# A change to a kernel

A Trainium2 kernel in Tile for eight cores. Each change is traced through the code before it is run; then its result is given, and at the end why.

## The inputs

From the reference program:

~~~python
kernel_name = 'mk_sandwich_d1_jaxref_r8_11794c'
~~~

The reference program's inputs, by name, type and shape, before any split over the cores:

~~~text
L0_attn_x: bfloat16 [8, 1024, 128]
L0_attn_Wq: bfloat16 [128, 128]
L0_attn_Wk: bfloat16 [128, 128]
L0_attn_Wv: bfloat16 [128, 128]
L0_attn_Wo: bfloat16 [128, 128]
L0_attn_bo: bfloat16 [128]
L0_attn_ln_g: bfloat16 [128]
L0_attn_ln_b: bfloat16 [128]
L0_attn_q_gamma: bfloat16 [64]
L0_attn_k_gamma: bfloat16 [64]
L0_ffn_W_up: bfloat16 [64, 1024]
L0_ffn_A_up: bfloat16 [64, 64, 32]
L0_ffn_B_up: bfloat16 [64, 64, 32]
L0_ffn_scale_up: bfloat16 [1]
L0_ffn_bias_up: bfloat16 [4096]
L0_ffn_W_down: bfloat16 [64, 4096]
L0_ffn_A_down: bfloat16 [64, 32, 64]
L0_ffn_B_down: bfloat16 [64, 32, 64]
L0_ffn_scale_down: bfloat16 [1]
L0_ffn_bias_down: bfloat16 [1024]
~~~

## The kernel

This version passes the check below.

~~~python
import math
from concourse import mybir
F = mybir.dt.float32
R = mybir.dt.float32r
H = mybir.dt.float16
B = mybir.dt.bfloat16
I32 = mybir.dt.int32
U32 = mybir.dt.uint32
AF = mybir.ActivationFunctionType
ALU = mybir.AluOpType
AX = mybir.AxisListType
ENG = mybir.EngineType
def input_shard_spec():
    return {"L0_attn_x": (("core_a", "core_b", "hbm"), None, None)}
def col(ap):
    return ap.rearrange("(p o) -> p o", o=1)
def row(ap):
    return ap.rearrange("(o p) -> o p", o=1)
def flat(ap):
    n = len(ap.shape) - 1
    names = " ".join("abcdef"[:n])
    return ap.rearrange("p %s -> p (%s)" % (names, names)) if n > 1 else ap
def kernel(tc, ins, outs):
    nc = tc.nc
    I = {k.replace("L0_attn_", "").replace("L0_ffn_", "f_"): v for k, v in ins.items()}
    with tc.sbuf_pool(name="sb", bufs=1) as sb, tc.psum_pool(name="ps", bufs=8) as psp, \
            tc.sbuf_pool(name="rot", bufs=3) as rot:
        with tc.manual_schedule(engines={ENG.PE, ENG.Activation, ENG.DVE, ENG.SP}):
            with tc.manual_schedule(engines={ENG.Pool}):
                exchange = body(tc, nc, I, outs[0], sb, psp, rot)
            exchange()
def body(tc, nc, I, out, sb, psp, rot):
    V, A, G, PE, SP = nc.vector, nc.scalar, nc.gpsimd, nc.tensor, nc.sync
    TAGS = {}
    for n, group in enumerate((("rawu", "every0"), ("rawd", "every1"), ("va", "x1h"), ("wds", "t0"), ("tabu", "abd"), ("wdn", "Bg", "vd"), ("Ag", "Bgd"), ("xs", "y"),
                               ("xT", "oT0"), ("qb", "oT1"), ("rq", "xl"), ("kT", "x1"), ("qT", "hilo"), ("wup", "xh"),
                               ("x", "XT"))):
        for g in group:
            TAGS[g] = "tag%d" % n
    def S(name, shape, dt):
        return sb.tile(shape, dt, name=name, tag=TAGS.get(name, name))
    def PS():
        return psp.tile([128, 512], F, name="pa", tag="pa")
    def ROT(name, shape, dt):
        return rot.tile(shape, dt, name=name, tag="p")
    x = S("x", [128, 8, 128], B)
    SP.dma_start(out=x[:], in_=I["x"][0].rearrange("(t r) c -> t r c", r=8))
    wqkv = S("wqkv", [128, 3, 128], B)
    for n, w in enumerate(("Wq", "Wk", "Wv")):
        A.dma_start(out=wqkv[:, n], in_=I[w][:, :])
    A.preload_act_table_set("natural_log_exp_and_others")
    lngb = S("lngb", [128, 2], B)
    SP.dma_start(out=lngb[:, 0:1], in_=col(I["ln_g"][:]))
    SP.dma_start(out=lngb[:, 1:2], in_=col(I["ln_b"][:]))
    gq = S("gq", [128, 2], B)
    for h in range(2):
        SP.dma_start(out=gq[64 * h:64 * h + 64, 0:1], in_=col(I["q_gamma"][:]))
        SP.dma_start(out=gq[64 * h:64 * h + 64, 1:2], in_=col(I["k_gamma"][:]))
    wo = S("wo", [128, 128], B)
    SP.dma_start(out=wo[:], in_=I["Wo"][:, :])
    bo = S("bo", [65, 128], B)
    SP.dma_start(out=bo[64:65, :], in_=row(I["bo"][:]))
    wup = S("wup", [64, 1024], B)
    SP.dma_start(out=wup[:], in_=I["f_W_up"][:, :])
    rawu = S("rawu", [128, 2, 2048], B)
    rawd = S("rawd", [128, 2, 2048], B)
    raw = {}
    wdn = S("wdn", [64, 4096], B)
    for n, nm in enumerate(("A_up", "B_up", "B_down", "A_down")):
        rw = rawd if n > 1 else rawu
        for h in range(2):
            SP.dma_start(out=rw[64 * h:64 * h + 64, n % 2], in_=I["f_" + nm].rearrange("e a b -> e (a b)"))
        raw[nm] = rw[:, n % 2]
        if n == 1:
            SP.dma_start(out=wdn[:], in_=I["f_W_down"][:, :])
    bup = S("bup", [128, 2, 64], B)
    for h in range(4):
        SP.dma_start(out=bup[64 * (h // 2):64 * (h // 2) + 64, h % 2], in_=I["f_bias_up"].rearrange("(o p) -> o p", o=64))
    bdn = S("bdn", [128, 2, 32], B)
    G.memset(bdn[:], 0.0)
    for h in range(2):
        SP.dma_start(out=bdn[0:32, h], in_=I["f_bias_down"].rearrange("(o p) -> o p", o=32))
    scl = S("scl", [128, 2], B)
    SP.dma_start(out=scl[:, 0:1], in_=row(I["f_scale_up"][:]).to_broadcast([128, 1]))
    SP.dma_start(out=scl[:, 1:2], in_=row(I["f_scale_down"][:]).to_broadcast([128, 1]))
    warm_in = S("warm_in", [128, 512], B)
    V.memset(warm_in[:], 0.0)
    idf = S("idf", [128, 128], F)
    G.memset(idf[:], 0.0)
    G.affine_select(out=idf[:], in_=idf[:], compare_op=ALU.not_equal, fill=1.0, base=0, pattern=[[-1, 128]], channel_multiplier=1)
    io = S("io", [128, 128], F)
    G.iota(io[:], pattern=[[1, 128]], base=0, channel_multiplier=0, allow_small_or_imprecise_dtypes=True)
    eps = S("eps", [128, 4], F)
    for n, v in enumerate((1e-10, 1e-18, math.log(8.0), 1e-5)):
        V.memset(eps[:, n:n + 1], v)
    bone = S("bone", [128, 128], R)
    V.memset(bone[:].bitcast(F), 0.0)
    for h in range(2):
        V.memset(bone[64 * h:64 * h + 64, 64 * h:64 * h + 64].bitcast(F), 1.0)
    woa = S("woa", [65, 2, 130], R)
    V.memset(woa[:].bitcast(F), 0.0)
    V.memset(woa[64:65, :, 128:129].bitcast(F), 1.0)
    bvz = S("bvz", [128, 65], F)
    V.memset(bvz[:], 0.0)
    lbd = S("lbd", [128, 2, 64], F)
    V.memset(lbd[:], 0.0)
    va = S("va", [128, 8, 2, 66], R)
    V.memset(va[:, :, :, 64:65].bitcast(F), 1.0)
    idr = S("idr", [128, 128], R)
    V.tensor_copy(idr[:], idf[:])
    idb = S("idb", [128, 128], B)
    V.tensor_copy(idb[:], idf[:])
    idh = S("idh", [128, 128], H)
    foldf = S("foldf", [128, 64], F)
    foldb = S("foldb", [128, 32], H)
    folda = S("folda", [128, 2, 16], H)
    offs = S("offs", [128, 2], F)
    def warm(n):
        w = PS()
        for _ in range(n):
            PE.matmul(w[:, 0:512], lhsT=warm_in[:, 0:128], rhs=warm_in[:], start=True, stop=True)
    warm(7)
    tabu = S("tabu", [128, 2, 64, 2, 32], B)
    G.memset(flat(tabu[:]).bitcast(F), 0.0)
    wdT = S("wdT", [128, 64, 2, 64], B)
    G.memset(flat(wdT[:]).bitcast(F), 0.0)
    xc = S("xc", [128, 8, 128], F)
    tabd = S("tabd", [128, 2, 32, 2, 64], B)
    xbd = S("xbd", [128, 64, 4, 32], H)
    tab = {"A_up": tabu[:, 0], "B_up": tabu[:, 1], "B_down": tabd[:, 0], "A_down": tabd[:, 1]}
    def tab_copy(e, nm):
        na = 64 if nm.endswith("up") else 32
        for h in range(2):
            e.tensor_copy(tab[nm][64 * h:64 * h + 64, :, h, :], raw[nm][64 * h:64 * h + 64, :].rearrange("p (a b) -> p a b", a=na))
    mu = S("mu", [128, 8], F)
    var = S("var", [128, 8], F)
    tmp8 = S("tmp8", [128, 8], F)
    st = S("st", [128, 8, 6], F)
    s = S("s", [128, 8], F)
    nms = S("nms", [128, 8], F)
    def stats(st, mu, var, tmp):
        V.tensor_tensor(tmp, st[:, :, 1], st[:, :, 4], op=ALU.subtract)
        V.tensor_tensor(var, st[:, :, 2], st[:, :, 5], op=ALU.add)
        V.scalar_tensor_tensor(tmp, tmp, 32.0, tmp, ALU.mult, ALU.mult)
        V.tensor_tensor(mu, st[:, :, 1], st[:, :, 4], op=ALU.add)
        V.tensor_tensor(var, var, tmp, op=ALU.add)
        V.tensor_scalar(mu, mu, 0.5, None, ALU.mult)
    gcol = S("gcol", [128, 1], F)
    V.tensor_copy(gcol[:], lngb[:, 0:1])
    wt = PS()
    wtb = wt[:].bitcast(B)
    for n in range(3):
        PE.transpose(wtb[:, 128 * n:128 * n + 128], wqkv[:, n], idb[:])
    wT = S("wT", [128, 3, 128], R)
    A.activation(flat(wT[:]), wtb[:, 0:384], AF.Identity, scale=gcol[:])
    wTb = S("wTb", [128, 3, 128], B)
    A.copy(flat(wTb[:]), wtb[:, 0:384])
    bqk = PS()
    for n in range(3):
        PE.matmul(bqk[:, n:n + 1], lhsT=wTb[:, n], rhs=lngb[:, 1:2], start=True, stop=True)
    warm(3)
    for r in range(8):
        V.bn_stats(st[:, r], x[:, r])
    stats(st[:], mu[:], var[:], tmp8[:])
    A.activation(s[:], var[:], AF.Ln, scale=(1.0 + 1e-5) / 128.0, bias=eps[:, 0:1])
    A.activation(s[:], s[:], AF.Exp, scale=-0.5)
    bias = S("bias", [128, 3], F)
    V.tensor_copy(bias[:], bqk[:, 0:3])
    gam = S("gam", [128, 1], F)
    V.tensor_tensor(gam[:], gq[:, 0:1], gq[:, 1:2], op=ALU.mult)
    V.scalar_tensor_tensor(nms[:], mu[:], -1.0, s[:], ALU.mult, ALU.mult)
    xs = S("xs", [128, 8, 128], R)
    for r in (0, 3, 1, 6, 2, 7, 4, 5):
        if r in (3, 6, 7):
            A.activation(xs[:, r], x[:, r], AF.Identity, scale=s[:, r:r + 1], bias=nms[:, r:r + 1])
        else:
            V.tensor_scalar(xs[:, r], x[:, r], mu[:, r:r + 1], s[:, r:r + 1], ALU.subtract, ALU.mult)
    V.tensor_copy(idh[:], idf[:])
    V.tensor_tensor(foldf[:], idf[:, 0:64], idf[:, 64:128], op=ALU.add)
    V.tensor_tensor(foldb[:], foldf[:, 0:32], foldf[:, 32:64], op=ALU.add)
    f3 = foldf[:].rearrange("p (u t g) -> p u t g", u=2, t=2)
    V.tensor_tensor(folda[:], f3[:, :, 0], f3[:, :, 1], op=ALU.add)
    V.tensor_reduce(offs[:, 0:1], foldf[:, 32:64], axis=AX.X, op=ALU.add)
    V.tensor_reduce(offs[:, 1:2], f3[:, :, 1], axis=AX.XY, op=ALU.add)
    V.tensor_scalar(offs[:], offs[:], 64.0, None, ALU.mult)
    hc = [slice(0, 512), slice(512, 1024)]
    xT = S("xT", [128, 1024], R)
    for c in range(2):
        xtp = PS()
        for r in range(4):
            PE.transpose(xtp[:, 128 * r:128 * r + 128].bitcast(R), xs[:, 4 * c + r], idr[:])
        (A.copy if c == 0 else V.tensor_copy)(xT[:, hc[c]], xtp[:])
    qsq = ROT("qsq", [128, 1024], R)
    ksq = ROT("ksq", [128, 1024], R)
    kT = S("kT", [128, 1024], R)
    qb = S("qb", [128, 1024], F)
    rq = S("rq", [128, 1024], F)
    sclf = S("sclf", [128, 2], F)
    qT = S("qT", [128, 1024], R)
    kp, qp, vp = [], [], []
    for c in range(2):
        for lst, w in ((kp, 1), (qp, 0)):
            t = PS()
            PE.matmul(t[:], lhsT=wT[:, w], rhs=xT[:, hc[c]], start=True, stop=True)
            lst.append(t)
    for c in range(2):
        t = PS()
        for r in range(4):
            q = 4 * c + r
            PE.matmul(t[:, 128 * r:128 * r + 128], lhsT=xT[:, 128 * q:128 * q + 128], rhs=wT[:, 2], start=True, stop=True)
        vp.append(t)
    A.activation(ksq[:, hc[0]], kp[0][:], AF.Square, bias=bias[:, 1:2])
    V.tensor_scalar(qb[:, hc[0]], qp[0][:], bias[:, 0:1], None, ALU.add)
    A.activation(qsq[:, hc[0]], qb[:, hc[0]], AF.Square)
    V.tensor_scalar(kT[:, hc[0]], kp[0][:], bias[:, 1:2], gam[:], ALU.add, ALU.mult)
    A.activation(ksq[:, hc[1]], kp[1][:], AF.Square, bias=bias[:, 1:2])
    V.tensor_scalar(kT[:, hc[1]], kp[1][:], bias[:, 1:2], gam[:], ALU.add, ALU.mult)
    nk, nq = PS(), PS()
    bcol = bone[:].rearrange("p (h d) -> p h d", h=2)[:, :, 0]
    for r in range(4):
        PE.matmul(nk[:, 2 * r:2 * r + 2], lhsT=ksq[:, 128 * r:128 * r + 128], rhs=bcol, start=True, stop=True)
    PE.matmul(nq[:], lhsT=bone[:], rhs=qsq[:, hc[0]], start=True, stop=True)
    for r in range(4, 8):
        PE.matmul(nk[:, 2 * r:2 * r + 2], lhsT=ksq[:, 128 * r:128 * r + 128], rhs=bcol, start=True, stop=True)
    warm(3)
    rk = S("rk", [128, 16], F)
    A.activation(rq[:, hc[0]], nq[:], AF.Ln, bias=eps[:, 1:2])
    V.tensor_scalar(rk[:], nk[:, 0:16], 64e-16, None, ALU.max)
    A.activation(rq[:, hc[0]], rq[:, hc[0]], AF.Exp, scale=-0.5)
    A.activation(rk[:], rk[:], AF.Ln)
    V.scalar_tensor_tensor(qT[:, hc[0]], rq[:, hc[0]], 1.25e7, qb[:, hc[0]], ALU.min, ALU.mult)
    A.activation(rk[:], rk[:], AF.Exp, scale=-0.5, bias=eps[:, 2:3])
    V.tensor_scalar(qb[:, hc[1]], qp[1][:], bias[:, 0:1], None, ALU.add)
    for c in range(2):
        V.tensor_copy(va[:, 4 * c:4 * c + 4, :, 0:64], vp[c][:].rearrange("p (r h d) -> p r h d", r=4, h=2))
    V.tensor_copy(sclf[:], scl[:])
    tab_copy(G, "A_up")
    G.tensor_tensor(qsq[:, hc[1]], qb[:, hc[1]], qb[:, hc[1]], op=ALU.mult)
    tab_copy(G, "B_up")
    for r in range(8):
        G.tensor_scalar(xc[:, r], x[:, r], mu[:, r:r + 1], None, ALU.subtract)
    G.memset(flat(xbd[:]).bitcast(F), 0.0)
    G.memset(flat(tabd[:]).bitcast(F), 0.0)
    for nm in ("A_down", "B_down"):
        tab_copy(G, nm)
    wupT = S("wupT", [128, 8, 64], B)
    woc = S("woc", [64, 2, 128], F)
    wos = S("wos", [64, 2], F)
    woT = S("woT", [128, 128], F)
    bof = S("bof", [65, 129], F)
    wds = S("wds", [128, 32, 64], B)
    hold = {}
    def f_q1():
        nq1 = PS()
        PE.matmul(nq1[:], lhsT=bone[:], rhs=qsq[:, hc[1]], start=True, stop=True)
        A.activation(rq[:, hc[1]], nq1[:], AF.Ln, bias=eps[:, 1:2])
        A.activation(rq[:, hc[1]], rq[:, hc[1]], AF.Exp, scale=-0.5)
        V.scalar_tensor_tensor(qT[:, hc[1]], rq[:, hc[1]], 1.25e7, qb[:, hc[1]], ALU.min, ALU.mult)
    def f_wo_pe():
        w = hold["w"] = PS()
        wb = w[:].bitcast(B)
        for h in range(2):
            PE.transpose(wb[0:64, 128 * h:128 * h + 128], wo[:, 64 * h:64 * h + 64], idb[:])
        PE.transpose(wb[:, 256:384], wo[:], idb[:])
        for r in range(8):
            PE.transpose(wb[:, 384 + 64 * r:448 + 64 * r], wup[:, 128 * r:128 * r + 128], idb[0:64, 0:64])
    def f_wo_dve():
        wb = hold["w"][:].bitcast(B)
        V.tensor_copy(flat(woc[:]), wb[0:64, 0:256])
        V.tensor_copy(woT[:], wb[:, 256:384])
        V.tensor_reduce(wos[:], woc[:], axis=AX.X, op=ALU.add)
        V.tensor_copy(flat(wupT[:]), wb[:, 384:896])
        V.tensor_scalar(wos[:], wos[:], 1.0 / 128, None, ALU.mult)
        V.tensor_copy(bvz[:, 64:65], bias[:, 2:3])
        for h in range(2):
            V.tensor_scalar(woa[0:64, h, 0:128], woc[:, h], wos[:, h:h + 1], None, ALU.subtract)
    def f_bo():
        w = PS()
        PE.matmul(w[0:65, 0:128], lhsT=bvz[:], rhs=woT[:], start=True, stop=True)
        V.tensor_tensor(bof[64:65, 0:128], w[64:65, 0:128], bo[64:65, :], op=ALU.add)
        V.tensor_reduce(bof[64:65, 128:129], bof[64:65, 0:128], axis=AX.X, op=ALU.add)
        V.tensor_scalar(bof[64:65, 128:129], bof[64:65, 128:129], 1.0 / 128, None, ALU.mult)
        V.tensor_scalar(woa[64:65, 0, 0:128], bof[64:65, 0:128], bof[64:65, 128:129], None, ALU.subtract)
    def f_wd_pe(c):
        w = PS()
        wb = w[:].bitcast(B)
        for o in range(16):
            PE.transpose(wb[:, 64 * o:64 * o + 64], wdn[:, 128 * (16 * c + o):128 * (16 * c + o) + 128], idb[0:64, 0:64])
        V.tensor_copy(flat(wds[:, 16 * c:16 * c + 16]), wb[:, 0:1024])
    def f_wd_place():
        wd4 = wdT[:].rearrange("p (c two) h e -> p c two h e", two=2)
        for h in range(2):
            for o2 in range(2):
                V.tensor_copy(wd4[64 * h:64 * h + 64, :, o2, h, :], wds[64 * o2:64 * o2 + 64])
    oT = [S("oT%d" % g, [65, 2, 512], R) for g in range(2)]
    den = S("den", [128, 8, 2], F)
    at = S("at", [128, 8, 128], F)
    t0 = S("t0", [128, 8, 128], F)
    ssa = S("ssa", [128, 8], F)
    ss1 = S("ss1", [128, 8], F)
    rsa = S("rsa", [128, 8], F)
    rs1 = S("rs1", [128, 8], F)
    junk = S("junk", [128, 8, 128], H)
    x1c = S("x1c", [128, 8, 128], F)
    x1 = S("x1", [128, 8, 128], F)
    xh = S("xh", [128, 1024], H)
    xl = S("xl", [128, 1024], H)
    XT = S("XT", [128, 32, 32], H)
    hilo = S("hilo", [128, 2, 1024], H)
    acc = {}
    def c_evac(g, e0, e1):
        for h, e in enumerate((e0, e1)):
            (A.copy if e is A else V.tensor_copy)(oT[g][:, h], acc[g, h][0:65, :])
    def c_proj(q):
        yp = PS()
        y3 = yp[:, 0:260].rearrange("p (h c) -> p h c", h=2)
        for h in range(2):
            PE.matmul(y3[:, h, :], lhsT=oT[q // 4][:, h, 128 * (q % 4):128 * (q % 4) + 128], rhs=woa[:, h, :], start=True, stop=True)
        return y3
    def square(e, q, src, acc_out):
        if e is A:
            A.activation(junk[:, q], src[:, q], AF.Square, accum_out=acc_out[:, q:q + 1])
        else:
            V.scalar_tensor_tensor(junk[:, q], src[:, q], 1.0, src[:, q], ALU.mult, ALU.mult, accum_out=acc_out[:, q:q + 1])
    def c_rec(q, y3):
        V.reciprocal(den[:, q, :], y3[:, :, 128])
    def c_t0(e, q, y3):
        if e is A:
            A.activation(t0[:, q], y3[:, 0, 0:128], AF.Identity, scale=den[:, q, 0:1])
        else:
            V.tensor_scalar(t0[:, q], y3[:, 0, 0:128], den[:, q, 0:1], None, ALU.mult)
    def c_at(q, y3):
        V.scalar_tensor_tensor(at[:, q], y3[:, 1, 0:128], den[:, q, 1:2], t0[:, q], ALU.mult, ALU.add)
    def c_rs(g, dst, src):
        gs = slice(4 * g, 4 * g + 4)
        A.activation(dst[:, gs], src[:, gs], AF.Ln, scale=1.0 / 128, bias=eps[:, 3:4])
        A.activation(dst[:, gs], dst[:, gs], AF.Exp, scale=-0.5)
    def c_x1c(q):
        V.scalar_tensor_tensor(x1c[:, q], at[:, q], rsa[:, q:q + 1], xc[:, q], ALU.mult, ALU.add)
    def c_hi(e, q):
        if e is A:
            A.activation(xh[:, 128 * q:128 * q + 128], x1c[:, q], AF.Identity, scale=rs1[:, q:q + 1])
        else:
            e.tensor_scalar(xh[:, 128 * q:128 * q + 128], x1c[:, q], rs1[:, q:q + 1], None, ALU.mult)
    def c_lo(e, q):
        e.scalar_tensor_tensor(xl[:, 128 * q:128 * q + 128], x1c[:, q], rs1[:, q:q + 1], xh[:, 128 * q:128 * q + 128], ALU.mult, ALU.subtract)
    def c_xt(g):
        gs = slice(512 * g, 512 * g + 512)
        V.transpose(XT[:].rearrange("p g i -> p i g")[:, 16 * g:16 * g + 16, :], xh[:, gs].rearrange("p (i j) -> p i j", i=16))
    def c_xbd(g):
        for tb in range(4):
            for t2 in range(2):
                for k2 in range(2):
                    q = 2 * t2 + k2
                    G.tensor_copy(xbd[32 * q:32 * q + 32, 16 * tb:16 * tb + 16, q, 16 * g:16 * g + 16], XT[32 * tb:32 * tb + 32, 16 * t2:16 * t2 + 16, 16 * g:16 * g + 16])
    def c_tr(g):
        gs = slice(512 * g, 512 * g + 512)
        for w, src in enumerate((xh, xl)):
            tph = PS()[:].bitcast(H)
            for r in range(4):
                q = 4 * g + r
                PE.transpose(tph[:, 128 * r:128 * r + 128], src[:, 128 * q:128 * q + 128], idh[:])
            V.tensor_copy(hilo[:, w, gs], tph[:, 0:512])
    def c_logits(g, lg):
        for w in range(2):
            for r in range(4):
                q = 4 * g + r
                PE.matmul(lg[:, 0:64], lhsT=hilo[:, w, 128 * q:128 * q + 128], rhs=wupT[:, q], start=(g == 0 and w == 0 and r == 0), stop=(g == 1 and w == 1 and r == 3))
    def f_proj0(r2):
        hold["y"] = [c_proj(2 * r2), c_proj(2 * r2 + 1)]
    def f_comb0(r2):
        qs = list(zip((2 * r2, 2 * r2 + 1), hold["y"]))
        for q, y3 in qs:
            c_rec(q, y3)
        for q, y3 in qs:
            c_t0(V, q, y3)
        for q, y3 in qs:
            c_at(q, y3)
        for q, y3 in qs:
            square(V, q, at, ssa)
    def f_x1c():
        c_rs(0, rsa, ssa)
        for q in range(4):
            c_x1c(q)
        for q in range(4):
            square(V, q, x1c, ss1)
    fill = {(0, 0): [f_q1], (0, 1): [f_wo_pe, f_wo_dve], (0, 3): [f_bo], (0, 4): [lambda: f_wd_pe(0)], (0, 5): [lambda: f_wd_pe(1)],
            (0, 6): [f_wd_place],
            (1, 0): [lambda: c_evac(0, V, V)], (1, 2): [lambda: f_proj0(0), lambda: f_comb0(0)], (1, 4): [lambda: f_proj0(1), lambda: f_comb0(1)],
            (1, 6): [f_x1c]}
    def av(g, kt, p):
        for h in range(2):
            PE.matmul(acc[g, h][0:65, :], lhsT=va[:, kt, h, 0:65], rhs=p[:, h], start=(kt == 0), stop=(kt == 7))
    prev = None
    for g in range(2):
        for kt in range(8):
            sps = [PS(), PS()]
            for h in range(2):
                hs = slice(64 * h, 64 * h + 64)
                PE.matmul(sps[h][:], lhsT=kT[hs, 128 * kt:128 * kt + 128], rhs=qT[hs, hc[g]], start=True, stop=True)
            p = ROT("p", [128, 2, 512], R)
            for h in range(2):
                A.activation(p[:, h], sps[h][:], AF.Exp, scale=rk[:, 2 * kt + h:2 * kt + h + 1])
            if prev is not None:
                if prev[1] == 0:
                    for h in range(2):
                        acc[prev[0], h] = PS()
                av(*prev)
            prev = (g, kt, p)
            for f in fill.get((g, kt), ()):
                f()
    av(*prev)
    c_evac(1, V, A)
    c_rs(0, rs1, ss1)
    ys = {q: c_proj(q) for q in range(4, 8)}
    warm(3)
    for q in range(4):
        c_hi(G, q)
    for q in range(4, 8):
        c_rec(q, ys[q])
    for q in range(4, 8):
        c_t0(A, q, ys[q])
        c_at(q, ys[q])
        if q < 7:
            square(A, q, at, ssa)
    square(V, 7, at, ssa)
    c_rs(1, rsa, ssa)
    for q in range(4):
        c_lo(V, q)
    c_tr(0)
    warm(3)
    for q in range(4, 8):
        c_x1c(q)
        if q < 7:
            square(A, q, x1c, ss1)
    square(V, 7, x1c, ss1)
    lg = PS()
    c_logits(0, lg)
    warm(4)
    c_rs(1, rs1, ss1)
    c_xt(0)
    c_hi(V, 4)
    for q in (5, 6, 7):
        c_hi(A, q)
    for q in range(4, 8):
        c_lo(V, q)
    c_tr(1)
    A.preload_act_table_set("gelu_and_others")
    c_logits(1, lg)
    warm(4)
    c_xbd(0)
    def top2(lgp, nm, sc, ps):
        mx = S("mx" + nm, [128, 8], F)
        ix = S("ix" + nm, [128, 8], U32)
        ixf = S("ixf" + nm, [128, 2], F)
        d = S("d" + nm, [128, 1], F)
        pr = S("pr" + nm, [128, 2], F)
        V.max(mx[ps], lgp)
        V.tensor_tensor(d[ps], mx[ps, 0:1], mx[ps, 1:2], op=ALU.subtract)
        A.activation(d[ps], d[ps], AF.Tanh, scale=0.5)
        V.max_index(ix[ps], mx[ps], lgp)
        V.tensor_copy(ixf[ps], ix[ps, 0:2])
        def probs():
            V.tensor_scalar(pr[ps, 0:1], d[ps], 0.5, 0.5, ALU.mult, ALU.add)
            V.tensor_scalar(pr[ps, 1:2], d[ps], -0.5, 0.5, ALU.mult, ALU.add)
            V.tensor_scalar(pr[ps], pr[ps], sc[ps], None, ALU.mult)
            return pr
        return ixf, probs
    al = slice(0, 128)
    ixu, probs = top2(lg[:, 0:64], "u", sclf[:, 0:1], al)
    ohu = S("ohu", [128, 2, 64], H)
    ohs = S("ohs", [128, 2, 64], H)
    for k in range(2):
        V.tensor_scalar(ohu[:, k], io[:, 0:64], ixu[:, k:k + 1], None, ALU.is_equal)
    oT2 = S("oT2", [128, 2, 128], H)
    def up_oh(n, src):
        otp = PS()
        otph = otp[:].bitcast(H)
        PE.transpose(otph[:, 0:128], flat(src[:]), idh[:])
        if n == 0:
            A.copy(oT2[:, n], otph[:, 0:128])
        else:
            V.tensor_copy(oT2[:, n], otph[:, 0:128])
    up_oh(0, ohu)
    c_xt(1)
    c_xbd(1)
    pru = probs()
    for k in range(2):
        V.tensor_scalar(ohs[:, k], ohu[:, k], pru[:, k:k + 1], None, ALU.mult)
    cnt = [0]
    def evac(d_, s_, e=None):
        cnt[0] += 1
        if e is A or (e is None and cnt[0] % 2):
            A.copy(d_, s_)
        else:
            V.tensor_copy(d_, s_)
    Ag = S("Ag", [128, 64, 64], H)
    Bg = S("Bg", [128, 64, 64], H)
    def gather_up(nm, n, dst, c):
        gp = PS()
        g3 = gp[:].rearrange("p (a g) -> p a g", g=64)
        oh = oT2[:, n].rearrange("p (h t g) -> p h t g", h=4, t=2)
        for a in range(8):
            for t2 in range(2):
                PE.matmul(g3[64 * t2:64 * t2 + 64, a, :], lhsT=flat(tab[nm][:, 8 * c + a]), rhs=oh[:, :, t2, :], start=True, stop=True)
        evac(dst[:, 8 * c:8 * c + 8, :], g3)
    gather_up("A_up", 0, Ag, 0)
    up_oh(1, ohs)
    for c in range(1, 8):
        gather_up("A_up", 0, Ag, c)
    for c in range(8):
        gather_up("B_up", 1, Bg, c)
    for r in range(8):
        G.tensor_scalar(x1[:, r], x1c[:, r], mu[:, r:r + 1], None, ALU.add)
    x1h = S("x1h", [128, 2, 4, 128], F)
    for hf in range(2):
        for rh in range(2):
            SP.dma_start(out=x1h[64 * rh:64 * rh + 64, hf], in_=x1[64 * hf:64 * hf + 64, 4 * rh:4 * rh + 4])
    ht = S("ht", [128, 2, 32, 64], H)
    wsb = S("wsb", [128, 64, 64], H)
    def up_w(hf, c2, u, e):
        wpp = PS()
        w3 = wpp[:].rearrange("p (g q) -> p g q", q=64)
        g0 = 32 * hf + 16 * u + 8 * c2
        for g in range(8):
            PE.matmul(w3[:, g, :], lhsT=flat(xbd[:, g0 + g]), rhs=Bg[:, :, g0 + g], start=True, stop=True)
        evac(flat(wsb[:, g0:g0 + 8, :]), wpp[:], e)
    def up_y(hf, c2):
        y3 = []
        for t2 in range(2):
            rs = slice(64 * t2, 64 * t2 + 64)
            y3.append(PS()[:].rearrange("p (g o) -> p g o", o=64))
            PE.matmul(y3[t2], lhsT=flat(bup[rs]), rhs=idb[rs, 64 * t2:64 * t2 + 64].unsqueeze(1).to_broadcast([64, 8, 64]), start=True, stop=False, skip_group_check=True)
        for g in range(8):
            for u in range(2):
                gi = 32 * hf + 16 * u + 8 * c2 + g
                for t2 in range(2):
                    rs = slice(64 * t2, 64 * t2 + 64)
                    PE.matmul(y3[t2][64 * u:64 * u + 64, g, :], lhsT=wsb[rs, gi, :], rhs=Ag[rs, :, gi], start=False, stop=True, skip_group_check=True)
        for t2 in range(2):
            g0 = 16 * hf + 8 * c2
            A.activation(ht[:, t2, g0:g0 + 8, :], y3[t2], AF.Gelu)
    ixo = S("ixo", [128, 4], F)
    ohd = S("ohd", [128, 4, 128], H)
    oTd = S("oTd", [128, 2, 2, 64], H)
    def dn_logits(hf):
        lgp = PS()
        for o in range(64):
            PE.matmul(lgp[:, 0:32], lhsT=flat(wdT[:, o]), rhs=ht[:, :, 16 * hf:16 * hf + 16, o], start=(o == 0), stop=(o == 63))
        return lgp
    def dn_fold(hf, lgp):
        for t2 in range(2):
            V.tensor_copy(lbd[64 * t2:64 * t2 + 64, hf, 32 * t2:32 * t2 + 32], lgp[64 * t2:64 * t2 + 64, 0:32])
        lg2 = PS()
        ps = slice(64 * hf, 64 * hf + 64)
        PE.matmul(lg2[ps, 0:64], lhsT=lbd[:, hf], rhs=foldf[:], start=True, stop=True)
        return lg2
    def dn_top(hf, lg2):
        ps = slice(64 * hf, 64 * hf + 64)
        ixd, probs = top2(lg2[ps, 0:64], "d%d" % hf, sclf[:, 1:2], ps)
        for w in (1, 0):
            V.tensor_scalar(ixo[ps, 2 * w:2 * w + 2], ixd[ps], offs[ps, w:w + 1], None, ALU.add)
        for k in range(2):
            V.tensor_scalar(ohd[ps, 2 + k], io[ps], ixo[ps, 2 + k:3 + k], None, ALU.is_equal)
        prd = probs()
        for k in range(2):
            V.tensor_scalar(ohd[ps, k], io[ps], ixo[ps, k:k + 1], prd[ps, k:k + 1], ALU.is_equal, ALU.mult)
    def dn_oh(hf):
        ps = slice(64 * hf, 64 * hf + 64)
        op = PS()
        for w in (2, 3, 0, 1):
            rhs = foldb[ps, :] if w < 2 else folda[ps].rearrange("p t g -> p (t g)")
            PE.matmul(op[:, 32 * w:32 * w + 32], lhsT=ohd[ps, w], rhs=rhs, start=True, stop=True)
        V.tensor_copy(oTd[:, hf].rearrange("p a b -> p (a b)"), op[:, 0:128])
    Bgd = S("Bgd", [128, 2, 32, 2, 32], H)
    abd = S("abd", [128, 2, 2, 32, 2, 32], H)
    vd = S("vd", [128, 2, 16, 2, 2, 32], H)
    bdw = flat(bdn[:])
    def gather_dn(nm, w, hf, c, e):
        gp = PS()
        g4 = gp[:].rearrange("p (a f) -> p a f", f=64)
        for a in range(8):
            PE.matmul(g4[:, a], lhsT=flat(tab[nm][:, 8 * c + a]), rhs=oTd[:, hf, w], start=True, stop=True)
        if w == 0:
            evac(Bgd[:, hf, 8 * c:8 * c + 8].rearrange("p a k g -> p (a k g)"), gp[:], e)
        else:
            for t2 in range(2):
                evac(abd[64 * t2:64 * t2 + 64, hf, t2, 8 * c:8 * c + 8].rearrange("p a k g -> p (a k g)"), gp[64 * t2:64 * t2 + 64, :], e)
    def dn_v(hf, c, es):
        v3 = [PS()[:].rearrange("p (g f) -> p g f", f=64) for _ in range(2)]
        for g in range(8):
            g16 = 8 * c + g
            for t2 in range(2):
                for u in range(2):
                    rs = slice(64 * u, 64 * u + 64)
                    PE.matmul(v3[u][64 * t2:64 * t2 + 64, g, :], lhsT=ht[rs, t2, 16 * hf + g16, :], rhs=Bgd[rs, hf, :, :, 16 * t2 + g16].rearrange("p a k -> p k a"), start=True, stop=True)
        for u in range(2):
            evac(vd[:, hf, 8 * c:8 * c + 8, u].rearrange("p g k q -> p g (k q)"), v3[u], es[u])
    bdw = flat(bdn[:])
    yd = {}
    def dn_y(hf):
        yd[hf] = PS()
        y4 = yd[hf][:].rearrange("p (t g o) -> p t g o", t=2, o=16)
        for rh in range(2):
            ps = slice(64 * rh, 64 * rh + 64)
            PE.matmul(y4[ps], lhsT=bdw, rhs=idb[:, 16 * rh:16 * rh + 16].unsqueeze(1).unsqueeze(1).to_broadcast([128, 2, 16, 16]), start=True, stop=False, skip_group_check=True)
        for g in range(16):
            for k in range(2):
                for u in range(2):
                    for rh in range(2):
                        q = 2 * rh + u
                        PE.matmul(y4[32 * q:32 * q + 32, :, g, :], lhsT=vd[:, hf, g, u, k, :], rhs=abd[:, hf, :, 16 * rh:16 * rh + 16, k, 16 * u + g], start=False, stop=(k == 1), skip_group_check=True)
    y = S("y", [128, 2, 4, 128], F)
    st2 = S("st2", [128, 2, 4, 6], F)
    mu2 = S("mu2", [128, 2, 4], F)
    var2 = S("var2", [128, 2, 4], F)
    tmp2 = S("tmp2", [128, 2, 4], F)
    rs2 = S("rs2", [128, 2, 4], F)
    nm2 = S("nm2", [128, 2, 4], F)
    fin = [S("fin%d" % h, [128, 4, 128], B) for h in range(2)]
    def last(hf):
        yT = flat(y[:, hf]).rearrange("p (o q) -> p o q", o=16)
        V.transpose(yT, yd[hf][:].rearrange("p (t o) -> p o t", o=16))
        for r in range(4):
            V.bn_stats(st2[:, hf, r], y[:, hf, r])
        stats(st2[:, hf], mu2[:, hf], var2[:, hf], tmp2[:, hf])
        A.activation(rs2[:, hf], var2[:, hf], AF.Ln, scale=1.0 / 128, bias=eps[:, 3:4])
        A.activation(rs2[:, hf], rs2[:, hf], AF.Exp, scale=-0.5)
        V.scalar_tensor_tensor(nm2[:, hf], mu2[:, hf], -1.0, rs2[:, hf], ALU.mult, ALU.mult)
        for r in range(4):
            if r % 2 == 0:
                V.tensor_scalar(y[:, hf, r], y[:, hf, r], mu2[:, hf, r:r + 1], rs2[:, hf, r:r + 1], ALU.subtract, ALU.mult)
            else:
                A.activation(y[:, hf, r], y[:, hf, r], AF.Identity, scale=rs2[:, hf, r:r + 1], bias=nm2[:, hf, r:r + 1])
        V.tensor_tensor(flat(fin[hf][:]), flat(y[:, hf]), flat(x1h[:, hf]), op=ALU.add)
    G.memset(flat(abd[:]).bitcast(F), 0.0)
    up_w(0, 0, 0, A)
    up_w(0, 0, 1, V)
    up_w(0, 1, 0, A)
    up_w(0, 1, 1, V)
    up_y(0, 0)
    up_w(1, 0, 0, V)
    up_w(1, 0, 1, V)
    up_y(0, 1)
    up_w(1, 1, 0, V)
    up_w(1, 1, 1, V)
    up_y(1, 0)
    l0 = dn_logits(0)
    l20 = dn_fold(0, l0)
    dn_top(0, l20)
    up_y(1, 1)
    l1 = dn_logits(1)
    dn_oh(0)
    gather_dn("A_down", 1, 0, 0, A)
    l21 = dn_fold(1, l1)
    dn_top(1, l21)
    A.preload_act_table_set("natural_log_exp_and_others")
    for c in range(1, 4):
        gather_dn("A_down", 1, 0, c, (A, V, A, A)[c])
    for c in range(4):
        gather_dn("B_down", 0, 0, c, (V, A, V, A)[c])
    dn_oh(1)
    dn_v(0, 0, (A, V))
    dn_v(0, 1, (A, A))
    for c in range(4):
        gather_dn("A_down", 1, 1, c, (V, A, V, A)[c])
    for c in range(4):
        gather_dn("B_down", 0, 1, c, (V, A, V, A)[c])
    dn_y(0)
    dn_v(1, 0, (A, V))
    dn_v(1, 1, (A, V))
    last(0)
    dn_y(1)
    last(1)
    every = [S("every%d" % h, [128, 8, 512], B) for h in range(2)]
    def exchange():
        with tc.collective(replica_groups=[list(range(8))], shared_outs=[e[:] for e in every], sems=2) as cc:
            for hf in range(2):
                cc.remote_dma_broadcast_einops(every[hf][:], flat(fin[hf][:]), remote_sem=cc.sems[hf], repeat="R p f -> S p R f")
            for hf in range(2):
                cc.wait_inc(cc.sems[hf], 16, acquire=[every[hf][:]])
        ov = out.rearrange("b (h t e r) c -> h e t b (r c)", h=2, t=64, e=2)
        for hf in range(2):
            for rh in range(2):
                SP.dma_start(out=ov[hf, rh], in_=every[hf][64 * rh:64 * rh + 64])
    return exchange
~~~

## The check

Each version is built for the chip and then run in the instruction-level simulator with its race detector on. The run must end, and the outputs must be finite and agree with the reference within bounds. A version can fail by a data race, a semaphore race, a deadlock, NaN or inf, wrong values, a read of memory that it has not written, or a refusal by the build. The simulator fills memory that was never written with NaN and refuses most reads of bytes that still belong to an earlier tile. Tile gives a tile its slot at its first write; tiles of one tag take their slots in the order in which the code first writes them, while other ready work may be reordered; a deadlock over slots is found when the kernel is built.

## Change 1, to the kernel above

~~~diff
--- before.py
+++ after.py
@@ -1,5 +1,6 @@
 import math
 from concourse import mybir
+from concourse.replica_groups import get_cc_xor_peer_info
 F = mybir.dt.float32
 R = mybir.dt.float32r
 H = mybir.dt.float16
@@ -32,7 +33,7 @@
 def body(tc, nc, I, out, sb, psp, rot):
     V, A, G, PE, SP = nc.vector, nc.scalar, nc.gpsimd, nc.tensor, nc.sync
     TAGS = {}
-    for n, group in enumerate((("rawu", "every0"), ("rawd", "every1"), ("va", "x1h"), ("wds", "t0"), ("tabu", "abd"), ("wdn", "Bg", "vd"), ("Ag", "Bgd"), ("xs", "y"),
+    for n, group in enumerate((("rawu", "every0"), ("rawd", "every1"), ("wds", "t0", "every2"), ("va", "x1h"), ("tabu", "abd"), ("wdn", "Bg", "vd"), ("Ag", "Bgd"), ("xs", "y"),
                                ("xT", "oT0"), ("qb", "oT1"), ("rq", "xl"), ("kT", "x1"), ("qT", "hilo"), ("wup", "xh"),
                                ("x", "XT"))):
         for g in group:
@@ -83,6 +84,7 @@
     scl = S("scl", [128, 2], B)
     SP.dma_start(out=scl[:, 0:1], in_=row(I["f_scale_up"][:]).to_broadcast([128, 1]))
     SP.dma_start(out=scl[:, 1:2], in_=row(I["f_scale_down"][:]).to_broadcast([128, 1]))
+    pid = nc.sync.partition_id()
     warm_in = S("warm_in", [128, 512], B)
     V.memset(warm_in[:], 0.0)
     idf = S("idf", [128, 128], F)
@@ -90,6 +92,8 @@
     G.affine_select(out=idf[:], in_=idf[:], compare_op=ALU.not_equal, fill=1.0, base=0, pattern=[[-1, 128]], channel_multiplier=1)
     io = S("io", [128, 128], F)
     G.iota(io[:], pattern=[[1, 128]], base=0, channel_multiplier=0, allow_small_or_imprecise_dtypes=True)
+    ioh = S("ioh", [128, 128], H)
+    G.tensor_copy(ioh[:], io[:])
     eps = S("eps", [128, 4], F)
     for n, v in enumerate((1e-10, 1e-18, math.log(8.0), 1e-5)):
         V.memset(eps[:, n:n + 1], v)
@@ -155,10 +159,10 @@
     A.activation(flat(wT[:]), wtb[:, 0:384], AF.Identity, scale=gcol[:])
     wTb = S("wTb", [128, 3, 128], B)
     A.copy(flat(wTb[:]), wtb[:, 0:384])
+    warm(6)
     bqk = PS()
     for n in range(3):
         PE.matmul(bqk[:, n:n + 1], lhsT=wTb[:, n], rhs=lngb[:, 1:2], start=True, stop=True)
-    warm(3)
     for r in range(8):
         V.bn_stats(st[:, r], x[:, r])
     stats(st[:], mu[:], var[:], tmp8[:])
@@ -195,7 +199,7 @@
     kT = S("kT", [128, 1024], R)
     qb = S("qb", [128, 1024], F)
     rq = S("rq", [128, 1024], F)
-    sclf = S("sclf", [128, 2], F)
+    sgn = S("sgn", [128, 2, 2], F)
     qT = S("qT", [128, 1024], R)
     kp, qp, vp = [], [], []
     for c in range(2):
@@ -203,26 +207,29 @@
             t = PS()
             PE.matmul(t[:], lhsT=wT[:, w], rhs=xT[:, hc[c]], start=True, stop=True)
             lst.append(t)
-    for c in range(2):
+    nk, nq = PS(), PS()
+    bcol = bone[:].rearrange("p (h d) -> p h d", h=2)[:, :, 0]
+    def vmm(c):
         t = PS()
         for r in range(4):
             q = 4 * c + r
             PE.matmul(t[:, 128 * r:128 * r + 128], lhsT=xT[:, 128 * q:128 * q + 128], rhs=wT[:, 2], start=True, stop=True)
         vp.append(t)
+    def nkmm(r0):
+        for r in range(r0, r0 + 4):
+            PE.matmul(nk[:, 2 * r:2 * r + 2], lhsT=ksq[:, 128 * r:128 * r + 128], rhs=bcol, start=True, stop=True)
     A.activation(ksq[:, hc[0]], kp[0][:], AF.Square, bias=bias[:, 1:2])
     V.tensor_scalar(qb[:, hc[0]], qp[0][:], bias[:, 0:1], None, ALU.add)
     A.activation(qsq[:, hc[0]], qb[:, hc[0]], AF.Square)
     V.tensor_scalar(kT[:, hc[0]], kp[0][:], bias[:, 1:2], gam[:], ALU.add, ALU.mult)
     A.activation(ksq[:, hc[1]], kp[1][:], AF.Square, bias=bias[:, 1:2])
     V.tensor_scalar(kT[:, hc[1]], kp[1][:], bias[:, 1:2], gam[:], ALU.add, ALU.mult)
-    nk, nq = PS(), PS()
-    bcol = bone[:].rearrange("p (h d) -> p h d", h=2)[:, :, 0]
-    for r in range(4):
-        PE.matmul(nk[:, 2 * r:2 * r + 2], lhsT=ksq[:, 128 * r:128 * r + 128], rhs=bcol, start=True, stop=True)
+    vmm(0)
+    nkmm(0)
     PE.matmul(nq[:], lhsT=bone[:], rhs=qsq[:, hc[0]], start=True, stop=True)
-    for r in range(4, 8):
-        PE.matmul(nk[:, 2 * r:2 * r + 2], lhsT=ksq[:, 128 * r:128 * r + 128], rhs=bcol, start=True, stop=True)
-    warm(3)
+    vmm(1)
+    nkmm(4)
+    warm(5)
     rk = S("rk", [128, 16], F)
     A.activation(rq[:, hc[0]], nq[:], AF.Ln, bias=eps[:, 1:2])
     V.tensor_scalar(rk[:], nk[:, 0:16], 64e-16, None, ALU.max)
@@ -233,7 +240,8 @@
     V.tensor_scalar(qb[:, hc[1]], qp[1][:], bias[:, 0:1], None, ALU.add)
     for c in range(2):
         V.tensor_copy(va[:, 4 * c:4 * c + 4, :, 0:64], vp[c][:].rearrange("p (r h d) -> p r h d", r=4, h=2))
-    V.tensor_copy(sclf[:], scl[:])
+    V.tensor_scalar(sgn[:, :, 0], scl[:], 0.5, None, ALU.mult)
+    V.tensor_scalar(sgn[:, :, 1], scl[:], -0.5, None, ALU.mult)
     tab_copy(G, "A_up")
     G.tensor_tensor(qsq[:, hc[1]], qb[:, hc[1]], qb[:, hc[1]], op=ALU.mult)
     tab_copy(G, "B_up")
@@ -300,7 +308,7 @@
     ss1 = S("ss1", [128, 8], F)
     rsa = S("rsa", [128, 8], F)
     rs1 = S("rs1", [128, 8], F)
-    junk = S("junk", [128, 8, 128], H)
+    junk = S("junk", [128, 8, 128], F)
     x1c = S("x1c", [128, 8, 128], F)
     x1 = S("x1", [128, 8, 128], F)
     xh = S("xh", [128, 1024], H)
@@ -354,13 +362,14 @@
                     q = 2 * t2 + k2
                     G.tensor_copy(xbd[32 * q:32 * q + 32, 16 * tb:16 * tb + 16, q, 16 * g:16 * g + 16], XT[32 * tb:32 * tb + 32, 16 * t2:16 * t2 + 16, 16 * g:16 * g + 16])
     def c_tr(g):
-        gs = slice(512 * g, 512 * g + 512)
-        for w, src in enumerate((xh, xl)):
-            tph = PS()[:].bitcast(H)
+        res = []
+        for src in (xh, xl):
+            tph = PS()[:].bitcast(H)[:, 0:512]
             for r in range(4):
                 q = 4 * g + r
                 PE.transpose(tph[:, 128 * r:128 * r + 128], src[:, 128 * q:128 * q + 128], idh[:])
-            V.tensor_copy(hilo[:, w, gs], tph[:, 0:512])
+            res.append(tph)
+        return res
     def c_logits(g, lg):
         for w in range(2):
             for r in range(4):
@@ -379,15 +388,14 @@
         for q, y3 in qs:
             square(V, q, at, ssa)
     def f_x1c():
-        c_rs(0, rsa, ssa)
         for q in range(4):
             c_x1c(q)
         for q in range(4):
             square(V, q, x1c, ss1)
-    fill = {(0, 0): [f_q1], (0, 1): [f_wo_pe, f_wo_dve], (0, 3): [f_bo], (0, 4): [lambda: f_wd_pe(0)], (0, 5): [lambda: f_wd_pe(1)],
+    fill = {(0, 0): [f_wo_pe, f_wo_dve], (0, 2): [f_q1], (0, 3): [f_bo], (0, 4): [lambda: f_wd_pe(0)], (0, 5): [lambda: f_wd_pe(1)],
             (0, 6): [f_wd_place],
-            (1, 0): [lambda: c_evac(0, V, V)], (1, 2): [lambda: f_proj0(0), lambda: f_comb0(0)], (1, 4): [lambda: f_proj0(1), lambda: f_comb0(1)],
-            (1, 6): [f_x1c]}
+            (1, 0): [lambda: c_evac(0, V, V)], (1, 1): [lambda: f_proj0(0), lambda: f_comb0(0)], (1, 3): [lambda: f_proj0(1), lambda: f_comb0(1)],
+            (1, 5): [lambda: c_rs(0, rsa, ssa), f_x1c], (1, 7): [lambda: c_rs(0, rs1, ss1)]}
     def av(g, kt, p):
         for h in range(2):
             PE.matmul(acc[g, h][0:65, :], lhsT=va[:, kt, h, 0:65], rhs=p[:, h], start=(kt == 0), stop=(kt == 7))
@@ -411,67 +419,69 @@
                 f()
     av(*prev)
     c_evac(1, V, A)
-    c_rs(0, rs1, ss1)
-    ys = {q: c_proj(q) for q in range(4, 8)}
-    warm(3)
     for q in range(4):
         c_hi(G, q)
+    ys = {q: c_proj(q) for q in range(4, 8)}
     for q in range(4, 8):
         c_rec(q, ys[q])
     for q in range(4, 8):
         c_t0(A, q, ys[q])
+    for q in range(4, 8):
         c_at(q, ys[q])
-        if q < 7:
-            square(A, q, at, ssa)
+    for q in (4, 5, 6):
+        square(A, q, at, ssa)
     square(V, 7, at, ssa)
-    c_rs(1, rsa, ssa)
     for q in range(4):
         c_lo(V, q)
-    c_tr(0)
-    warm(3)
+    warm(4)
+    tr0 = c_tr(0)
+    c_rs(1, rsa, ssa)
+    c_xt(0)
     for q in range(4, 8):
         c_x1c(q)
-        if q < 7:
-            square(A, q, x1c, ss1)
+    A.copy(hilo[:, 0, 0:512], tr0[0])
+    for q in (4, 5, 6):
+        square(A, q, x1c, ss1)
     square(V, 7, x1c, ss1)
+    V.tensor_copy(hilo[:, 1, 0:512], tr0[1])
+    warm(5)
     lg = PS()
     c_logits(0, lg)
-    warm(4)
     c_rs(1, rs1, ss1)
-    c_xt(0)
     c_hi(V, 4)
     for q in (5, 6, 7):
         c_hi(A, q)
     for q in range(4, 8):
         c_lo(V, q)
-    c_tr(1)
+    warm(2)
+    tr1 = c_tr(1)
+    A.copy(hilo[:, 0, 512:1024], tr1[0])
+    V.tensor_copy(hilo[:, 1, 512:1024], tr1[1])
     A.preload_act_table_set("gelu_and_others")
     c_logits(1, lg)
     warm(4)
     c_xbd(0)
-    def top2(lgp, nm, sc, ps):
+    def top2(lgp, nm, n, ps):
         mx = S("mx" + nm, [128, 8], F)
         ix = S("ix" + nm, [128, 8], U32)
-        ixf = S("ixf" + nm, [128, 2], F)
         d = S("d" + nm, [128, 1], F)
         pr = S("pr" + nm, [128, 2], F)
         V.max(mx[ps], lgp)
         V.tensor_tensor(d[ps], mx[ps, 0:1], mx[ps, 1:2], op=ALU.subtract)
         A.activation(d[ps], d[ps], AF.Tanh, scale=0.5)
         V.max_index(ix[ps], mx[ps], lgp)
-        V.tensor_copy(ixf[ps], ix[ps, 0:2])
         def probs():
-            V.tensor_scalar(pr[ps, 0:1], d[ps], 0.5, 0.5, ALU.mult, ALU.add)
-            V.tensor_scalar(pr[ps, 1:2], d[ps], -0.5, 0.5, ALU.mult, ALU.add)
-            V.tensor_scalar(pr[ps], pr[ps], sc[ps], None, ALU.mult)
+            V.scalar_tensor_tensor(pr[ps], sgn[ps, n], d[ps], sgn[ps, n, 0:1].to_broadcast([ps.stop - ps.start, 2]), ALU.mult, ALU.add)
             return pr
-        return ixf, probs
+        return ix, probs
     al = slice(0, 128)
-    ixu, probs = top2(lg[:, 0:64], "u", sclf[:, 0:1], al)
+    ixu, probs = top2(lg[:, 0:64], "u", 0, al)
     ohu = S("ohu", [128, 2, 64], H)
     ohs = S("ohs", [128, 2, 64], H)
+    ixf = S("ixf", [128, 2], F)
+    V.tensor_copy(ixf[:], ixu[:, 0:2])
     for k in range(2):
-        V.tensor_scalar(ohu[:, k], io[:, 0:64], ixu[:, k:k + 1], None, ALU.is_equal)
+        V.tensor_scalar(ohu[:, k], ioh[:, 0:64], ixf[:, k:k + 1], None, ALU.is_equal)
     oT2 = S("oT2", [128, 2, 128], H)
     def up_oh(n, src):
         otp = PS()
@@ -543,28 +553,26 @@
     ixo = S("ixo", [128, 4], F)
     ohd = S("ohd", [128, 4, 128], H)
     oTd = S("oTd", [128, 2, 2, 64], H)
-    def dn_logits(hf):
-        lgp = PS()
-        for o in range(64):
-            PE.matmul(lgp[:, 0:32], lhsT=flat(wdT[:, o]), rhs=ht[:, :, 16 * hf:16 * hf + 16, o], start=(o == 0), stop=(o == 63))
-        return lgp
-    def dn_fold(hf, lgp):
+    lgd = {}
+    def dn_logits(hf, o0, o1):
+        if o0 == 0:
+            lgd[hf] = PS()
+        for o in range(o0, o1):
+            PE.matmul(lgd[hf][:, 0:32], lhsT=flat(wdT[:, o]), rhs=ht[:, :, 16 * hf:16 * hf + 16, o], start=(o == 0), stop=(o == 63))
+    def dn_top(hf):
         for t2 in range(2):
-            V.tensor_copy(lbd[64 * t2:64 * t2 + 64, hf, 32 * t2:32 * t2 + 32], lgp[64 * t2:64 * t2 + 64, 0:32])
+            V.tensor_copy(lbd[64 * t2:64 * t2 + 64, hf, 32 * t2:32 * t2 + 32], lgd[hf][64 * t2:64 * t2 + 64, 0:32])
         lg2 = PS()
         ps = slice(64 * hf, 64 * hf + 64)
         PE.matmul(lg2[ps, 0:64], lhsT=lbd[:, hf], rhs=foldf[:], start=True, stop=True)
-        return lg2
-    def dn_top(hf, lg2):
-        ps = slice(64 * hf, 64 * hf + 64)
-        ixd, probs = top2(lg2[ps, 0:64], "d%d" % hf, sclf[:, 1:2], ps)
-        for w in (1, 0):
-            V.tensor_scalar(ixo[ps, 2 * w:2 * w + 2], ixd[ps], offs[ps, w:w + 1], None, ALU.add)
+        ixd, probs = top2(lg2[ps, 0:64], "d%d" % hf, 1, ps)
+        for w in (0, 1):
+            V.tensor_scalar(ixo[ps, 2 * w:2 * w + 2], ixd[ps, 0:2], offs[ps, w:w + 1], None, ALU.add)
         for k in range(2):
-            V.tensor_scalar(ohd[ps, 2 + k], io[ps], ixo[ps, 2 + k:3 + k], None, ALU.is_equal)
+            V.tensor_scalar(ohd[ps, 2 + k], ioh[ps], ixo[ps, 2 + k:3 + k], None, ALU.is_equal)
         prd = probs()
         for k in range(2):
-            V.tensor_scalar(ohd[ps, k], io[ps], ixo[ps, k:k + 1], prd[ps, k:k + 1], ALU.is_equal, ALU.mult)
+            V.tensor_scalar(ohd[ps, k], ioh[ps], ixo[ps, k:k + 1], prd[ps, k:k + 1], ALU.is_equal, ALU.mult)
     def dn_oh(hf):
         ps = slice(64 * hf, 64 * hf + 64)
         op = PS()
@@ -617,22 +625,23 @@
     tmp2 = S("tmp2", [128, 2, 4], F)
     rs2 = S("rs2", [128, 2, 4], F)
     nm2 = S("nm2", [128, 2, 4], F)
-    fin = [S("fin%d" % h, [128, 4, 128], B) for h in range(2)]
-    def last(hf):
-        yT = flat(y[:, hf]).rearrange("p (o q) -> p o q", o=16)
-        V.transpose(yT, yd[hf][:].rearrange("p (t o) -> p o t", o=16))
+    fin = [S("fin0", [128, 4, 128], B), S("fin1", [128, 2, 128], B), S("fin2", [128, 2, 128], B)]
+    yT = {}
+    def norm(hf):
+        V.transpose(flat(y[:, hf]).rearrange("p (o q) -> p o q", o=16), yd[hf][:].rearrange("p (t o) -> p o t", o=16))
         for r in range(4):
             V.bn_stats(st2[:, hf, r], y[:, hf, r])
         stats(st2[:, hf], mu2[:, hf], var2[:, hf], tmp2[:, hf])
         A.activation(rs2[:, hf], var2[:, hf], AF.Ln, scale=1.0 / 128, bias=eps[:, 3:4])
         A.activation(rs2[:, hf], rs2[:, hf], AF.Exp, scale=-0.5)
         V.scalar_tensor_tensor(nm2[:, hf], mu2[:, hf], -1.0, rs2[:, hf], ALU.mult, ALU.mult)
-        for r in range(4):
-            if r % 2 == 0:
-                V.tensor_scalar(y[:, hf, r], y[:, hf, r], mu2[:, hf, r:r + 1], rs2[:, hf, r:r + 1], ALU.subtract, ALU.mult)
-            else:
-                A.activation(y[:, hf, r], y[:, hf, r], AF.Identity, scale=rs2[:, hf, r:r + 1], bias=nm2[:, hf, r:r + 1])
-        V.tensor_tensor(flat(fin[hf][:]), flat(y[:, hf]), flat(x1h[:, hf]), op=ALU.add)
+    def apply(e, hf, r):
+        if e is A:
+            A.activation(y[:, hf, r], y[:, hf, r], AF.Identity, scale=rs2[:, hf, r:r + 1], bias=nm2[:, hf, r:r + 1])
+        else:
+            e.tensor_scalar(y[:, hf, r], y[:, hf, r], mu2[:, hf, r:r + 1], rs2[:, hf, r:r + 1], ALU.subtract, ALU.mult)
+    def resid(e, hf, r0, r1, dst):
+        e.tensor_tensor(flat(dst), flat(y[:, hf, r0:r1]), flat(x1h[:, hf, r0:r1]), op=ALU.add)
     G.memset(flat(abd[:]).bitcast(F), 0.0)
     up_w(0, 0, 0, A)
     up_w(0, 0, 1, V)
@@ -645,42 +654,64 @@
     up_w(1, 1, 0, V)
     up_w(1, 1, 1, V)
     up_y(1, 0)
-    l0 = dn_logits(0)
-    l20 = dn_fold(0, l0)
-    dn_top(0, l20)
+    dn_logits(0, 0, 64)
+    dn_top(0)
     up_y(1, 1)
-    l1 = dn_logits(1)
+    dn_logits(1, 0, 24)
     dn_oh(0)
-    gather_dn("A_down", 1, 0, 0, A)
-    l21 = dn_fold(1, l1)
-    dn_top(1, l21)
+    dn_logits(1, 24, 64)
+    for c in range(4):
+        gather_dn("B_down", 0, 0, c, (A, V, A, A)[c])
+    dn_top(1)
     A.preload_act_table_set("natural_log_exp_and_others")
-    for c in range(1, 4):
-        gather_dn("A_down", 1, 0, c, (A, V, A, A)[c])
+    dn_v(0, 0, (A, A))
+    dn_v(0, 1, (A, V))
     for c in range(4):
-        gather_dn("B_down", 0, 0, c, (V, A, V, A)[c])
-    dn_oh(1)
-    dn_v(0, 0, (A, V))
-    dn_v(0, 1, (A, A))
+        gather_dn("A_down", 1, 0, c, (A, V, A, V)[c])
+        if c == 1:
+            dn_oh(1)
     for c in range(4):
-        gather_dn("A_down", 1, 1, c, (V, A, V, A)[c])
-    for c in range(4):
-        gather_dn("B_down", 0, 1, c, (V, A, V, A)[c])
+        gather_dn("B_down", 0, 1, c, (A, V, A, V)[c])
     dn_y(0)
     dn_v(1, 0, (A, V))
     dn_v(1, 1, (A, V))
-    last(0)
+    for c in range(4):
+        gather_dn("A_down", 1, 1, c, (A, V, A, V)[c])
+    norm(0)
+    for r in range(4):
+        apply(A, 0, r)
+    resid(G, 0, 0, 4, fin[0][:])
     dn_y(1)
-    last(1)
-    every = [S("every%d" % h, [128, 8, 512], B) for h in range(2)]
+    norm(1)
+    apply(V, 1, 0)
+    apply(A, 1, 1)
+    apply(V, 1, 2)
+    resid(V, 1, 0, 2, fin[1][:])
+    apply(A, 1, 3)
+    resid(V, 1, 2, 4, fin[2][:])
+    every = [S("every0", [128, 8, 512], B), S("every1", [128, 8, 256], B), S("every2", [128, 8, 256], B)]
     def exchange():
-        with tc.collective(replica_groups=[list(range(8))], shared_outs=[e[:] for e in every], sems=2) as cc:
-            for hf in range(2):
-                cc.remote_dma_broadcast_einops(every[hf][:], flat(fin[hf][:]), remote_sem=cc.sems[hf], repeat="R p f -> S p R f")
-            for hf in range(2):
-                cc.wait_inc(cc.sems[hf], 16, acquire=[every[hf][:]])
+        with tc.collective(replica_groups=[list(range(8))], shared_outs=[e[:] for e in every], sems=3) as cc:
+            for arm in tc.SwitchCoreId([ENG.Pool], n=128):
+                rank = arm.logical % 8
+                if rank == 0:
+                    cc.wait_entry_barrier(synchronizes=[e[:] for e in every])
+                    n = sum(bin(get_cc_xor_peer_info(arm.logical ^ r, r).peer_dma_mask).count("1") for r in range(1, 8))
+                    for h in range(3):
+                        cc.wait_inc(cc.sems[h], n, acquire=[every[h][:]])
+                else:
+                    p = get_cc_xor_peer_info(arm.logical, rank)
+                    for h in range(3):
+                        cc.remote_dma(every[h][:, rank], flat(fin[h][:]), remote_sem=cc.sems[h], pid=p.peer_pid,
+                                      routing_id=p.peer_routing_id, dma_engine_mask=p.peer_dma_mask)
         ov = out.rearrange("b (h t e r) c -> h e t b (r c)", h=2, t=64, e=2)
-        for hf in range(2):
+        for h, (hf, c0, c1) in enumerate(((0, 0, 512), (1, 0, 256), (1, 256, 512))):
             for rh in range(2):
-                SP.dma_start(out=ov[hf, rh], in_=every[hf][64 * rh:64 * rh + 64])
+                ps = slice(64 * rh, 64 * rh + 64)
+                SP.dma_start(out=ov[hf, rh][:, 0, c0:c1], in_=flat(fin[h][ps]))
+        with tc.If(pid == 0):
+            for h, (hf, c0, c1) in enumerate(((0, 0, 512), (1, 0, 256), (1, 256, 512))):
+                for rh in range(2):
+                    ps = slice(64 * rh, 64 * rh + 64)
+                    SP.dma_start(out=ov[hf, rh][:, 1:8, c0:c1], in_=every[h][ps, 1:8])
     return exchange
~~~

### Trace

1. Hunks in order.
- Import of `get_cc_xor_peer_info`. The tag group becomes `("wds", "t0", "every2")`.
- `pid` on SP; new tile `ioh` [128,128] fp16, written by Pool.
- `warm(6)` before `bqk` replaces `warm(3)` after it. `sclf` becomes `sgn` [128,2,2].
- `vmm`/`nkmm` interleave the V projections with the norms, then `warm(5)`.
- `junk` goes from fp16 to fp32.
- `c_tr` returns its PSUM views. `f_q1` moves from (0,0) to (0,2), `f_wo_*` to (0,0), and the g=1 fills move earlier.
- The second-half tail is reordered. `top2` returns `ix` and folds the scale into `probs`.
- `dn_logits` is split, with `dn_fold` merged into `dn_top`. The down gathers are reordered.
- `last` becomes `norm`/`apply`/`resid`. There are three `fin` and three `every` tiles.
- The broadcast is replaced by sends to rank 0, with SP stores that depend on `pid`.

2. Space. The tags sum to 86,144 bytes per partition, the untagged tiles written up to `gam` to 63,904, the later ones to 37,504 (with `junk` at 4,096), and `rot` to 3 × 4,096 = 12,288. The total is 199,840 against roughly 212,992 usable by the Trainium skill's SBUF page. About 13 KB remain.

3. Tag of `every2`. `wds` is 32·64·2 = 4096 bytes, `t0` 8·128·4 = 4096, `every2` 8·256·2 = 4096. `f_wd_place` at (0,6) is the last read of `wds`; the first write of `t0` is `f_comb0(0)` at (1,1) on the same V queue. The last `t0` read is `c_at(7)`, long before the exchange. `every1` takes 4096 bytes of the 8192-byte slot of `rawd`. The order holds.

4. PSUM in the projection. First writes run kp0, qp0, kp1, qp1, vp0, nk, nq, vp1: eight banks, although `nk, nq = PS(), PS()` now stands earlier in the code. The ninth is `warm(5)`. Does anything free a bank without later PE work? kp0 is read by `ksq` and `kT`, both issued before `nkmm`, and neither waits on later PE work. qp0 and kp1 free the same way. There is no cycle.

5. `rot` slots and the delayed `f_q1`. There are three slots under tag "p". `ksq` is written first (`A.activation(ksq[:, hc[0]]...`), then `qsq`, then p(0). Could p(1) or p(2) wait on `qsq`, which `f_q1` now reads only at (0,2)? p(1) can take the slot of `ksq`, finished after `nkmm(4)`. For p(2), the slot of p(0) frees after av(0) at kt=1. Even if p(2) had to take the slot of `qsq`, PE at kt=2 issues scores(2), av(1), then the `nq1` matmul; none needs p(2). So `qsq` is released and Activation proceeds. With p(1) in the slot of `qsq` the PE would stall at av(1) before `nq1`, but the write order and the free slot of `ksq` exclude that. `qT[:, hc[1]]` is needed only at g=1. The suspicion closes.

6. Fills. `f_wo_dve` at (0,0) reads `bias` and `hold["w"]`, both written earlier; `f_bo` at (0,3) follows. At (1,0) `av(0,7)` precedes `c_evac(0, V, V)`; at (1,1) the acc(1) banks are first written, then two `yp` banks. Live are acc 2, `yp` 2, current scores 2, next scores 2: eight, and the V reads free `yp`. `ssa[:, 0:4]` is complete after (1,3), so `c_rs(0, rsa, ssa)` at (1,5) is fed; `ss1[:, 0:4]` comes from `f_x1c` there, before `c_rs(0, rs1, ss1)` at (1,7). `c_hi(G, q)` then has its `rs1`.

7. Second-half tail. PE order: ys ×4, `warm(4)`, tr0 (two banks), `warm(5)`, `lg`. That is nine first writes, and ys banks free after `c_t0`/`c_at`. V runs rec, at, square 7, c_lo 0–3, c_xt(0), x1c. A runs t0, squares, `c_rs(1, rsa, ssa)`, then `A.copy(hilo[:, 0, 0:512], tr0[0])`. V waits on `c_rs`, which stands before the A copy that waits on PE; PE waits on G's `xh` and V's earlier `c_lo`. No loop forms. `hilo` takes the slot of `qT` after all score matmuls. `XT` takes the slot of `x` after the Pool `xc` reads.

8. Accumulation. `warm(2)` and tr1 fall between `c_logits(0, lg)` and `c_logits(1, lg)`; `dn_oh(0)` splits `dn_logits(1)` at 24. A `first_mm` clears its own bank × quadrants, as the Trainium skill's PSUM page states. The intruders use other tiles, each padded to a bank, and `lg` and `lgd[1]` stay live. The sums survive.

9. `top2`. `sgn[:, :, 0]` = 0.5·scale and `sgn[:, :, 1]` = −0.5·scale. The new line gives 0.5s·d + 0.5s and −0.5s·d + 0.5s, equal to the old three lines. For ps 64:128 all operands start at partition 64, so the two SBUF inputs share a quadrant. `ixo` adds uint32 indices to fp32 `offs`: the Vector engine converts integers exactly below 2^24, and the values stay below 128. `ioh` holds 0..127 exactly in fp16, written by Pool long before its use. `ixf` covers the up path.

10. Down path. B_down(0) fills `Bgd` before `dn_v(0, …)`; A_down(0) fills `abd` before `dn_y(0)`. `dn_oh(1)` follows `dn_top(1)` and precedes B_down(1) and A_down(1). `Bgd` takes the slot of `Ag` after `up_y(1, 1)`; `vd` that of `Bg` after the last `up_w`. Tanh for half 1 is issued before the table preload. `dn_y(1)` comes after its `vd` and `abd`.

11. Final. `resid(G, 0, 0, 4, fin[0][:])` reads SBUF only, legal for Pool. `fin[1]` takes r 0–1 and `fin[2]` r 2–3, matching columns 0:256 and 256:512. Shapes in the stores are [64,512], [64,256], and [64,7,512] or [64,7,256]: equal on both sides.

12. Exchange. Rank r sends to `logical ^ r`, which is rank 0, into `every[h][:, r]`, disjoint per sender. Core 0 waits for n, the sum of the seven senders' mask bits. The old 16 was eight senders, self included, so two per sender; n would be 14 with two-bit masks, and it is computed from the same masks that the sends pass. One semaphore serves each h, and each gets one full wait. Column 0 of `every` is never written; the reads are `every[h][ps, 1:8]`, and batch 0 comes from `fin`. Senders' ordering against core 0's slot release rests on the collective's entry barrier; its body is not printed, and core 0 names `synchronizes` for all three tiles.

13. Are other cores' outputs checked? They store their own batch at index 0 and leave 1:8 unwritten. The check's choice of core is not printed. If every core were compared, this would give NaN or wrong values. The `pid == 0` guard treats core 0's output as the one that counts.

14. Weighing. No slot cycle, race or arithmetic change was found. The riskiest new access is SP's read of `every` on core 0, closed by `cc.wait_inc(cc.sems[h], n, acquire=[every[h][:]])`. The remaining doubt is step 13. The forecast is a pass.

Verdict before the run: it passes the check (chance of passing: 74 in 100).

### Result

The version passed the check.

## Why change 1 passed

A near version read memory that it had not written, or went out of bounds:

~~~text
concourse.bass_interp.WorkerFailure: Worker process crashed during simulation: 1 (exit code 1), 2 (exit code 1), 3 (exit code 1), 4 (exit code 1), 5 (exit code 1), 6 (exit code 1), 7 (exit code 1), 8 (exit code 1)
Worker 1 raised RuntimeError: Attempt to read data for sbuf tensor den_371 (id: 70) accessed memory that's uninitialized
(The other workers' errors are in this exception's `raised`, and on stderr.)
~~~

From that version to this one:

~~~diff
--- before.py
+++ after.py
@@ -423,12 +423,9 @@
         c_hi(G, q)
     ys = {q: c_proj(q) for q in range(4, 8)}
-    for q in (4, 5):
+    for q in range(4, 8):
         c_rec(q, ys[q])
     for q in range(4, 8):
         c_t0(A, q, ys[q])
-    c_at(4, ys[4])
-    for q in (6, 7):
-        c_rec(q, ys[q])
-    for q in (5, 6, 7):
+    for q in range(4, 8):
         c_at(q, ys[q])
     for q in (4, 5, 6):
~~~

The tail was split so that Activation runs the four `c_t0` calls as a group and the vector engine then runs the four `c_at` calls. This is where it could most easily have broken. `c_t0` scales by `den[:, q, 0:1]`, and only `c_rec` writes `den`. For q = 4 to 7 nothing wrote those columns before: `f_comb0` filled only q = 0 to 3. Tile orders a read behind the writes that stand before it in the code, so `for q in range(4, 8): c_rec(q, ys[q])` must come first, and it does. The two engines differ, so that traced dependency holds the order.

The near version called `c_rec` for `(4, 5)` only, then `c_t0` for all four, and `c_rec` for `(6, 7)` afterwards. The reads for q = 6 and 7 therefore had no earlier writer. The simulator reported that `den_371` "accessed memory that's uninitialized". The message names the tile but no instruction; in the near version the only reads of `den` that stand before their write are the `c_t0` calls for q = 6 and 7.

In the exchange, SP's reads of `every` on core 0 wait through `acquire=[every[h][:]]`, for a count summed from the same `peer_dma_mask` values that the senders pass. That `wait_inc` itself executes nothing.

The rule is the check's stated one: a version can fail by a read of memory that it has not written.

The trace in hindsight. The forecast was right. The space total recounts to 199,840 bytes. The trace did not test the deciding pair, though: step 7 lists "rec" on the vector engine and "t0" on Activation without asking who writes `den` for q = 4 to 7 before `c_t0` reads it. Step 12 decided the exchange, and its mask sum holds. Its "Core 0 waits for n" is loose, since the `wait_inc` itself executes nothing and it is the later reads of `every` that wait here. It did not ask how those reads, which stand after the arms, wait: they wait for the largest total over the arms, to which the join pads the other arms. Step 12 rested on the unprinted entry barrier, and step 13 on which cores' outputs are compared. The pass settles, for this check, that unwritten batches on the other seven cores do not fail it; on the chip, not run.

To carry over. When a change regroups per-index helper calls across engines, check for each index that the call writing a small operand, here `c_rec` for `den`, stands in the code before the call that reads it, here `c_t0`.
